# A change to a kernel

A Trainium2 kernel in raw Bass. Each change is traced through the code before it is run; then its result is given, and at the end why.

## The inputs

From the reference program:

~~~python
kernel_name = 'mk_sandwich_d2_jaxref_r8_4eff46'
~~~

The reference program's inputs, by name, type and shape:

~~~text
L0_attn_x: float32 [2, 512, 512]
L0_attn_codes_attn: int32 [4, 512, 512]
L0_attn_scales_attn: float32 [4, 512, 8]
L0_attn_codes_gu: int32 [2, 1792, 512]
L0_attn_scales_gu: float32 [2, 1792, 8]
L0_attn_codes_down: int32 [512, 1792]
L0_attn_scales_down: float32 [512, 28]
L0_attn_lora_A_h: float32 [6, 16, 512]
L0_attn_lora_A_down: float32 [16, 1792]
L0_attn_lora_B_attn: float32 [4, 512, 16]
L0_attn_lora_B_gu: float32 [2, 1792, 16]
L0_attn_lora_B_down: float32 [512, 16]
L0_ffn_W_base: float32 [512, 512]
L0_ffn_b_base: float32 [512]
L0_ffn_W_router: float32 [8, 512]
L0_ffn_b_router: float32 [8]
L0_ffn_lora_A: float32 [8, 512, 16]
L0_ffn_lora_B: float32 [8, 16, 512]
L1_attn_Wqkv: float32 [512, 544]
L1_attn_Wo: float32 [512, 512]
L1_ffn_W_gate: float32 [512, 8]
L1_ffn_b_gate: float32 [8]
L1_ffn_W_e: float32 [8, 512, 512]
L1_ffn_b_e: float32 [8, 512]
~~~

## The kernel

This version passes the check below. Parts that the changes do not touch are left out, as marked.

~~~python
from contextlib import ExitStack
import concourse.bass as bass
from concourse import mybir
F32 = mybir.dt.float32
F16 = mybir.dt.float16
BF16 = mybir.dt.bfloat16
I32 = mybir.dt.int32
U32 = mybir.dt.uint32
ALU = mybir.AluOpType
ACT = mybir.ActivationFunctionType
AX_X = mybir.AxisListType.X
P = 128
T = 1024
TT = T // P
D = 512
KC = D // P
HF = T // 512
INTER = 1792
OC = INTER // P
HEADS, HD = 32, 16
NE = 8
R = 16
WSCALE = 256.0
EPS = 1e-5
NEG = -1e30
# ... lines 26 to 29 left out
LA = {"qk": 0, "v": 512, "o": 1024, "gu": 1536, "down": 2048}
LA_N = 2048 + INTER
LB = {"qk": 0, "v": 512, "o": 1024, "gu": 1536, "down": 1536 + 2 * INTER}
LB_N = 2048 + 2 * INTER
N_ATTN, N_GU, N_DOWN = 8, 14, 7
N_HU = N_ATTN + N_GU + N_DOWN
def nf4_line(i, j):
    s = (NF4[j] - NF4[i]) / (j - i)
    return s, NF4[i] - s * i
POS = [nf4_line(8, 9), nf4_line(10, 11), nf4_line(12, 13), nf4_line(14, 15)]
MINUS = [tuple(-a for a in nf4_line(i, i + 1)) for i in (6, 4, 2, 0)]
class Ring:
    def __init__(self, sem, name, slots, keys):
        self.slots = slots
        self.n = len(slots)
        self.index = {k: i for i, k in enumerate(keys)}
        assert len(self.index) == len(keys)
        self.full_sems = [sem(f"{name}_full{s}") for s in range(self.n)]
        self.free_sems = [sem(f"{name}_free{s}") for s in range(self.n)]
    def at(self, key):
        return self.slots[self.index[key] % self.n]
    def full(self, key):
        return self.full_sems[self.index[key] % self.n]
    def free(self, key):
        return self.free_sems[self.index[key] % self.n]
    def wait_free(self, eng, key):
        use = self.index[key] // self.n
        if use:
            eng.wait_ge(self.free(key), use)
    def wait_full(self, eng, key):
        eng.wait_ge(self.full(key), self.index[key] // self.n + 1)
    def wait_read(self, eng, key):
        eng.wait_ge(self.free(key), self.index[key] // self.n + 1)
    def wait_all_free(self, eng):
        total = len(self.index)
        for s in range(self.n):
            uses = (total - s + self.n - 1) // self.n
            if uses:
                eng.wait_ge(self.free_sems[s], uses)
def sandwich(nc, I, out):
    ctx = ExitStack()
    with ctx:
        sems = {}
        def S(name):
            if name not in sems:
                sems[name] = ctx.enter_context(nc.semaphore(name))
            return sems[name]
        ARENA = 207 * 1024
        arena = ctx.enter_context(nc.sbuf_tensor("arena", [P, ARENA // 4], F32))
        K = 1024
        def at(offset, cols, dt=F32):
            size = cols * {F32: 4, I32: 4, U32: 4, F16: 2, BF16: 2}[dt]
            assert offset % 4 == 0 and size % 4 == 0 and offset + size <= ARENA, (offset, size)
            v = arena[:, offset // 4:(offset + size) // 4]
            return v if dt == F32 else v.bitcast(dt)
        def grid(offset, a, b, dt=F32):
            return at(offset, a * b, dt).rearrange("p (a b) -> p a b", a=a)
        X = grid(0, TT, D)
        M16 = [grid(0, KC, T, F16), grid(8 * K, KC, T, F16)]
        SG = grid(0, 4, 512)
        HFULL = grid(8 * K, 4, 512)
        XT = [grid(16 * K, KC, T, F16), grid(24 * K, KC, T, F16)]
        GUW = [[grid(o * K, KC, 512, F16) for o in halves_at]
               for halves_at in ((96, 100), (88, 92), (64, 68), (16, 20), (24, 28), (72, 100), (16, 20))]
        X1T = [grid(32 * K, KC, T, F16), grid(40 * K, KC, T, F16)]
        XN_A = grid(32 * K, 4, D)
        H16 = [grid(48 * K, OC, T, F16), grid(76 * K, OC, T, F16)]
        MW = [grid(48 * K, KC, D, F16), grid(52 * K, KC, D, F16)]
        OW = [grid(56 * K, KC, D, F16), grid(60 * K, KC, D, F16)]
        L32 = at(64 * K, LA_N + LB_N)
        DW = [grid(104 * K, OC, D, F16), grid(118 * K, OC, D, F16)]
        MSUM = grid(104 * K, KC, D)
        PB = grid(132 * K, 4, 1024)
        NB = grid(148 * K, 2, 1024)
        LN_ = grid(156 * K, 3, 1024)
        CODES = grid(168 * K, 2, 1024, I32)
        SC = grid(176 * K, 2, 1024)
        L16 = at(184 * K, LA_N + LB_N, F16)
        STAGE = [at(132 * K, 2048), at(140 * K, 2048)]
        PT4 = at(132 * K, 4096).rearrange("p (s h t) -> p s h t", s=2, h=4)
        XN_C = grid(132 * K, 2, D)
        YN_B = grid(136 * K, 2, D)
        XN_B = grid(148 * K, 2, D)
        YN = grid(152 * K, 2, D)
        OT = grid(148 * K, 2, D)
        STAGE_E = [at(156 * K, 2048), at(164 * K, 2048)]
        o = 156 * K
        BW = [grid(o, KC, D, F16), grid(o + 4 * K, KC, D, F16)]
        o += 8 * K
        QW = [grid(o, KC, D, F16), grid(o + 4 * K, KC, D, F16)]
        o += 8 * K
        WOW = [grid(o, KC, D, F16), grid(o + 4 * K, KC, D, F16)]
        o += 8 * K
        BE = at(o, NE * D, F16)
        o += 8 * K
        RN = NE + NE * R
        RW = [grid(o, KC, RN, F16), grid(o + KC * RN * 2, KC, RN, F16)]
        o += KC * RN * 4
        LBW = [at(o, D, F16), at(o + K, D, F16)]
        o += 2 * K
        BB = at(o, D, F16)
        o += K
        KW = [grid(o, KC, P, F16), grid(o + K, KC, P, F16)]
        o += 2 * K
        VW = [grid(o, KC, HD, F16), grid(o + KC * HD * 2, KC, HD, F16)]
        o += KC * HD * 4
        GW = [grid(o, KC, NE, F16), grid(o + KC * NE * 2, KC, NE, F16)]
        o += KC * NE * 4
        assert o <= 199 * K
        HWF = grid(o, 2, P)
        o += K
        RSB = grid(o + K, 2, RN)
        HWT = grid(o, 2, 2 * P, F16)
# ... lines 143 to 145 left out
        IDF = at(o, P)
# ... lines 147 to 149 left out
        ONES = at(o, P, F16)
        o += 2 * P
        IDB = at(o, P, BF16)
        o += 2 * P
        MASKQ = at(o, P, BF16)
        o += 2 * P
        MASKK = at(o, P, BF16)
        o += 2 * P
        SMALL = at(o, (ARENA - o) // 4)
        so = [0]
        def small(a, b=1):
            v = SMALL[:, so[0]:so[0] + a * b].rearrange("p (a b) -> p a b", a=a)
            so[0] += a * b
            return v
        norms = [(s, w) for s in "ABCD" for w in "xy"]
        slots = {k: 4 if k == ("A", "x") else 2 for k in norms}
        STAT = {k: small(slots[k], 6) for k in norms}
        MV = {k: small(slots[k], 2) for k in norms}
        SD = {k: small(slots[k], 1) for k in norms}
        RS = {k: small(slots[k], 1) for k in norms}
        NM = {k: small(slots[k], 1) for k in norms}
        EPSX = small(1, 1)[:, 0, :]
        EPSY = small(1, 1)[:, 0, :]
        RB = small(1, NE)[:, 0, :]
        GB = small(1, NE)[:, 0, :]
        INVK = small(1, NE)[:, 0, :]
        CUM = small(3, 4 + NE)
        ZB = small(6, NE)
        GS = small(TT, NE)
        LT = small(NE, NE)
        CMP = small(2, NE * NE)
        QX = [grid(32 * K + 32 * K * b, HEADS, 512, F16) for b in range(HF)]
        ATTN = grid(96 * K, TT, D)
        Q16 = [grid(112 * K, KC, T, F16), grid(120 * K, KC, T, F16)]
        K16 = [at(128 * K, T, F16), at(130 * K, T, F16)]
        KX = at(201 * K, T, F16)
        V1 = grid(152 * K, TT, 32)
        MX = grid(153 * K, TT, HEADS)
        MROW = at(154 * K, T, F16)
        RDEN = grid(128 * K, 2, 16)
        EW = [[grid((o + 4 * h) * K, KC, D, F16) for h in range(2)] for o in (112, 120, 32, 40, 48, 56, 64, 72)]
        YACC = grid(80 * K, 2, D)
        YE = grid(84 * K, 2, D)
        YZ = grid(88 * K, 2, D)
        psum = ctx.enter_context(nc.psum_tensor("psum", [P, 8, 512], F32))
        def banks(first, count, each=1):
            return [psum[:, i, :] if each == 1 else psum[:, i:i + each, :] for i in range(first, first + count * each, each)]
        j_hf = [(j, hf) for j in range(KC) for hf in range(HF)]
# ... lines 198 to 204 left out
        ring_b = Ring(S, "mix", banks(2, 4), range(TT))
        STEPS_B = TT + 6
        small_tiles = []
        for s in range(STEPS_B):
            small_tiles += [("TC", s - 6)] if 0 <= s - 6 < TT else []
            small_tiles += [("TB", s - 2), ("r", s - 2)] if 0 <= s - 2 < TT else []
            small_tiles += [("H", s - 3)] if 0 <= s - 3 < TT else []
        ring_s = Ring(S, "small", banks(6, 2), small_tiles)
        proj = [[("k", b)] + [("v", 4 * b + i) for i in range(4)] + [("q", j, b) for j in range(KC)] for b in range(HF)]
        ring_p = Ring(S, "proj", banks(0, 2), proj[0] + proj[1])
        proj_split = [key for p in proj for key in p if key[0] != "v"]
        proj_at = {TT + 2: proj[0][:5], TT + 3: proj[0][5:7], TT + 4: proj[0][7:]}
        max_tiles = []
        for tt in range(TT):
            max_tiles += [(tt, h) for h in range(HEADS)] + [(tt, "t")]
        ring_max = Ring(S, "max", banks(0, 2), max_tiles)
        score_tiles = [(b, hg, j, hp) for b in range(HF) for hg in range(8) for j in range(4) for hp in range(2)]
        ring_sc = Ring(S, "score", banks(2, 2, 2), score_tiles)
        groups = [(b, hg) for b in range(HF) for hg in range(8)]
        ring_pv = Ring(S, "pv", banks(6, 2), [k for g in groups for k in (("pv", *g), ("pt", *g))])
        STEPS_D = TT + 3
# ... lines 226 to 239 left out
        NW = len(pieces) - NE
        N_FIRST = 4
        def stage(i):
            if i >= NW:
                q = i - NW
                return STAGE_E[q % 2], S(f"stage_e{q % 2}"), q // 2 + 1, i - 2 if q >= 2 else None
            if i >= N_FIRST:
                return STAGE[1], S("stage1"), N_FIRST // 2 + i - N_FIRST + 1, i - 1
            return STAGE[i % 2], S(f"stage{i % 2}"), i // 2 + 1, i - 2 if i >= 2 else None
# ... lines 249 to 266 left out
        STEPS_A = N_HU + 2
        assert max(taken_at) < STEPS_A
        def two_tiles(i):
            return range(2 * i, 2 * i + 2) if 0 <= i < TT // 2 else ()
        def flat(v):
            return v.rearrange("p a b -> p (a b)") if len(v.shape) == 3 else v
        def cols(n):
            return n // 2, n % 2
        def hu_weight(n, half):
            if n < N_ATTN:
                m, kh = cols(n)
                return (OW if m == 3 else MW)[half][:, 2 * kh:2 * kh + 2, :]
            if n < N_ATTN + N_GU:
                c, kh = cols(n - N_ATTN)
                return GUW[c][half][:, 2 * kh:2 * kh + 2, :]
            j = 2 * (n - N_ATTN - N_GU)
            return DW[half][:, j:j + 2, :]
        def n_scale_dmas(n):
            return sum(2 if i >= N_ATTN + N_GU else 1 for i in range(n % 2, n + 1, 2))
        q_dram = [nc.dram_tensor(f"q_half{i}", (D, T), F16, kind="Internal").ap() for i in range(2)]
        k_dram = [nc.dram_tensor(f"k_half{i}", (HD, T), F16, kind="Internal").ap() for i in range(2)]
        m_dram = nc.dram_tensor("minus_max", (HEADS, T), F16, kind="Internal").ap()
# ... lines 289 to 338 left out
            def load_piece(i):
                name, src, n, _ = pieces[i]
                slot, loaded, _, previous = stage(i)
                if previous is None:
                    if i < NW:
                        sp.wait_ge(S("w_low"), N_HU - 4)
                else:
                    sp.wait_ge(S("piece"), previous + 1)
                sp.dma_start(slot[:, 0:n], src).then_inc(loaded, 16)
# ... lines 348 to 390 left out
            def scaled(n):
                pool.wait_ge(S("table"), n + 1)
                pool.wait_ge(S(f"scales{n % 2}"), 16 * n_scale_dmas(n))
                v = PB[:, n % 4, :].rearrange("p (k o) -> p k o", k=2)
                dst = MSUM[:, 2 * n:2 * n + 2, :] if n < 2 else v
                sc = SC[:, n % 2, :]
                s = sc.rearrange("p (k o) -> p k o", k=2) if n >= N_ATTN + N_GU else \
                    sc[:, 0:512].rearrange("p (a o) -> p a o", a=1).to_broadcast([P, 2, 512])
                nc.gpsimd.tensor_tensor(dst, v, s, ALU.mult).then_inc(S("scaled"), 1)
            def low(n):
                pool.wait_ge(S("w_high"), n - 3)
                nc.gpsimd.tensor_tensor(hu_weight(n, 1), PB[:, n % 4, :].rearrange("p (k o) -> p k o", k=2),
                                        hu_weight(n, 0), ALU.subtract).then_inc(S("w_low"), 1)
            n_low = [0]
            def lora_low(c_first, c_last):
                (a0, b0), (a1, b1) = c_first, c_last
                for p0, n_p, c0, c1 in ((32, 32, a0, a1), (96, 32, a0, a1), (64, 64, LA_N + b0, LA_N + b1)):
                    v16, v32 = L16[p0:p0 + n_p, c0:c1], L32[p0:p0 + n_p, c0:c1]
                    nc.gpsimd.tensor_tensor(v16, v32, v16, ALU.subtract).then_inc(S("lora_low"), 1)
                    n_low[0] += 1
                    pool.wait_ge(S("lora_low"), n_low[0])
# ... lines 412 to 444 left out
        def _(act):
            def ln_out(s, tt, src, eps, out_tile, sig):
                act.wait_ge(S(s + "y_stat"), 4 * tt + 2)
                nc.scalar.activation(SD[s, "y"][:, tt % 2, :], MV[s, "y"][:, tt % 2, 1:2], ACT.Sqrt, bias=eps).then_inc(S(s + "y_sd"), 1)
                act.wait_ge(S(s + "y_stat"), 4 * tt + 4)
                if tt >= 2:
                    act.wait_ge(S(s + "x_new"), tt - 1)
                nc.scalar.activation(out_tile, src, ACT.Identity, bias=NM[s, "y"][:, tt % 2, :],
                                     scale=RS[s, "y"][:, tt % 2, :]).then_inc(sig, 1)
            def ln_in_sd(s, tt):
                act.wait_ge(S(s + "x_stat"), 4 * tt + 2)
                nc.scalar.activation(SD[s, "x"][:, tt % 2, :], MV[s, "x"][:, tt % 2, 1:2], ACT.Sqrt, bias=EPS).then_inc(S(s + "x_sd"), 1)
            def ln_in(s, tt, xn, ring, key):
                act.wait_ge(S(s + "x_stat"), 4 * tt + 4)
                if tt >= 2:
                    ring.wait_full(act, key(tt - 2))
                nc.scalar.activation(xn[:, tt % 2, :], X[:, tt, :], ACT.Identity, bias=NM[s, "x"][:, tt % 2, :],
                                     scale=RS[s, "x"][:, tt % 2, :]).then_inc(S(s + "xn"), 1)
            def high(dst, src, scale, sig):
                nc.scalar.activation(dst, src, ACT.Copy, scale=scale).then_inc(sig, 1)
            def t_high(s, tt, ring, key):
                ring.wait_full(act, key)
                high(XT[0][:, :, P * tt:P * tt + P], ring.at(key).rearrange("p (k t) -> p k t", k=KC), 1.0, S(s + "t_high"))
# ... lines 468 to 537 left out
            def piece_high(i):
                name, src, n, dst = pieces[i]
                slot, loaded, count, _ = stage(i)
                act.wait_ge(loaded, 16 * count)
                d = flat(dst[0]) if isinstance(dst, list) else dst
                high(d, slot[:, 0:n], WSCALE, S("piece_high"))
            for i in range(N_FIRST):
                piece_high(i)
            def take_projection(key):
                ring_p.wait_full(act, key)
                if key[0] == "v":
                    if key[1] == 0:
                        act.wait_ge(S("v1_ones"), 2)
                    nc.scalar.activation(V1[:, key[1], 0:HD], ring_p.at(key)[:, 0:HD], ACT.Copy,
                                         scale=1 / WSCALE).then_inc(ring_p.free(key), 1)
                elif key[0] == "k":
                    high(K16[0][:, 512 * key[1]:512 * key[1] + 512], ring_p.at(key), HD ** -0.5 / WSCALE, S("proj_high"))
                else:
                    high(Q16[0][:, key[1], 512 * key[2]:512 * key[2] + 512], ring_p.at(key), 1 / WSCALE, S("proj_high"))
            for s in range(STEPS_B):
                if 0 <= s - 4 < TT:
                    t = s - 4
                    ring_s.wait_full(act, ("H", t))
                    high(HWT[:, t % 2, 0:P], ring_s.at(("H", t))[:, 0:P], 1.0, S("hw_high"))
                if 0 <= s - 6 < TT:
# ... lines 563 to 572 left out
                if 0 <= t < TT:
                    ring_b.wait_full(act, t)
                    ln_out("B", t, ring_b.at(t), EPS * WSCALE ** 2, YN_B[:, t % 2, :], ring_b.free(t))
                    ln_in_sd("C", t)
                    ln_in("C", t, XN_C, ring_s, lambda i: ("TC", i))
                if 0 <= s - 2 < TT:
                    t = s - 2
                    ring_s.wait_full(act, ("r", t))
                    if t >= 2:
                        act.wait_ge(S("hw"), t - 1)
                    nc.scalar.activation(RSB[:, t % 2, :], ring_s.at(("r", t))[:, 0:RN], ACT.Copy,
                                         scale=1 / WSCALE).then_inc(ring_s.free(("r", t)), 1)
                if 2 <= s < 2 + NW - N_FIRST:
                    piece_high(N_FIRST + s - 2)
                for key in proj_at.get(s, []):
                    take_projection(key)
            for key in proj[1]:
                take_projection(key)
            def minus_max(tt):
                ring_max.wait_full(act, (tt, "t"))
                nc.scalar.activation(MROW[0:HEADS, P * tt:P * tt + P], ring_max.at((tt, "t"))[0:HEADS, 0:P],
                                     ACT.Copy, scale=-1.0).then_inc(ring_max.free((tt, "t")), 1)
            def probs(b, hg, j):
                i = (b * 8 + hg) * 4 + j
                w = 512 - P * j
                if i >= 2:
                    pb, phg, pj = (i - 2) // 32, (i - 2) // 4 % 8, (i - 2) % 4
                    if pj == 3:
                        ring_pv.wait_full(act, ("pv", pb, phg))
                    else:
                        act.wait_ge(S("pv_done"), 3 * (pb * 8 + phg) + pj + 1)
                for hp in range(2):
                    ring_sc.wait_full(act, (b, hg, j, hp))
                    nc.scalar.activation(PT4[:, i % 2, 2 * hp:2 * hp + 2, 0:w], ring_sc.at((b, hg, j, hp))[:, :, 0:w],
                                         ACT.Exp).then_inc(ring_sc.free((b, hg, j, hp)), 1)
            for tt in range(4):
                minus_max(tt)
            for b in range(HF):
                for hg in range(8):
                    for j in range(4):
                        probs(b, hg, j)
                    if b == 1 and hg < NE - 2:
                        if hg == 0:
                            act.wait_ge(S("qk_out0"), 16 * (2 + 2 * KC))
                            act.wait_ge(S("qk_out1"), 16 * (2 + 2 * KC))
                        if hg == 2:
                            ring_sc.wait_full(act, (0, 7, 3, 1))
                        piece_high(NW + hg)
                    if b == 0 and hg % 2 == 1:
                        minus_max(4 + hg // 2)
            def a_high(tt):
                ring_tail.wait_full(act, ("aT", tt))
                high(XT[0][:, :, P * tt:P * tt + P], ring_tail.at(("aT", tt)).rearrange("p (k t) -> p k t", k=KC), 1.0, S("a_high"))
            def last_ln(tt):
                act.wait_ge(S("Dy_stat"), 4 * tt + 2)
                nc.scalar.activation(SD["D", "y"][:, tt % 2, :], MV["D", "y"][:, tt % 2, 1:2], ACT.Sqrt, bias=EPS).then_inc(S("Dy_sd"), 1)
                act.wait_ge(S("Dy_stat"), 4 * tt + 4)
                if tt >= 2:
                    act.wait_ge(S("Dx_new"), tt - 1)
                nc.scalar.activation(YZ[:, tt % 2, :], YACC[:, tt % 2, :], ACT.Identity, bias=NM["D", "y"][:, tt % 2, :],
                                     scale=RS["D", "y"][:, tt % 2, :]).then_inc(S("Dyn"), 1)
            for s in range(STEPS_D):
                if s < TT:
                    a_high(s)
                if s < 2:
                    if s == 0:
                        ring_sc.wait_full(act, (1, 7, 3, 1))
                    piece_high(NW + NE - 2 + s)
                if 0 <= s - 2 < TT:
                    t_high("D", s - 2, ring_tail, ("TD", s - 2))
                t = s - 1
# ... lines 644 to 649 left out
                for e in range(NE if t >= 0 else 0):
# ... lines 651 to 658 left out
                    nc.scalar.activation(YE[:, i % 2, :] if e else YACC[:, t % 2, :], ring_tail.at(("e", e, t)),
                                         ACT.Relu, scale=GS[:, t, e:e + 1]).then_inc(ring_tail.free(("e", e, t)), 1)
                    if e == 2 and t:
                        last_ln(t - 1)
            last_ln(TT - 1)
        @block.vector
        def _(dve):
            V = nc.vector
            def stats(s, w, tt, src):
                i = tt % 2
                done = S(s + w + "_stat")
                V.bn_stats(STAT[s, w][:, i, :], src).then_inc(done, 1)
                dve.wait_ge(done, 4 * tt + 1)
                V.bn_aggr(MV[s, w][:, i, :], STAT[s, w][:, i, :]).then_inc(done, 1)
                dve.wait_ge(S(s + w + "_sd"), tt + 1)
                V.reciprocal(RS[s, w][:, i, :], SD[s, w][:, i, :]).then_inc(done, 1)
                dve.wait_ge(done, 4 * tt + 3)
                V.scalar_tensor_tensor(out=NM[s, w][:, i, :], in0=MV[s, w][:, i, 0:1], scalar=-1.0, in1=RS[s, w][:, i, :],
                                       op0=ALU.mult, op1=ALU.mult).then_inc(done, 1)
            def add_residual(s, tt, yn):
                V.tensor_tensor(X[:, tt, :], X[:, tt, :], yn[:, tt % 2, :], ALU.add).then_inc(S(s + "x_new"), 1)
                dve.wait_ge(S(s + "x_new"), tt + 1)
            def low(dst, src, scale, hi, sig):
                V.scalar_tensor_tensor(out=dst, in0=src, scalar=scale, in1=hi, op0=ALU.mult,
                                       op1=ALU.subtract).then_inc(sig, 1)
            def t_low(s, tt, ring, key):
                cols_ = slice(P * tt, P * tt + P)
                dve.wait_ge(S(s + "t_high"), tt + 1)
                low(XT[1][:, :, cols_], ring.at(key).rearrange("p (k t) -> p k t", k=KC), 1.0,
                    XT[0][:, :, cols_], ring.free(key))
            V.memset(L32[:, LA_N:LA_N + LB_N], 0.0).then_inc(S("lora_zero_b"), 1)
            V.memset(CUM, 0.0).then_inc(S("cum_zero"), 1)
            def fold(n):
                for i in range(2, 8):
                    k = 6 * n + i - 2
                    acc = NB[:, n % 2, :] if i % 2 else PB[:, n % 4, :]
                    dve.wait_ge(S("line"), 8 * n + i + 1)
                    if i >= 4:
                        dve.wait_ge(S("fold"), k - 1)
                    V.tensor_tensor(acc, acc, LN_[:, k % 3, :], ALU.max).then_inc(S("fold"), 1)
                dve.wait_ge(S("fold"), 6 * n + 6)
                V.tensor_tensor(PB[:, n % 4, :], PB[:, n % 4, :], NB[:, n % 2, :], ALU.subtract).then_inc(S("table"), 1)
# ... lines 701 to 714 left out
            for n in range(STEPS_A):
# ... lines 716 to 721 left out
                for tt in two_tiles(n - 1):
# ... lines 723 to 726 left out
                    V.scalar_tensor_tensor(out=NM["A", "x"][:, i, :], in0=MV["A", "x"][:, i, 0:1], scalar=-1.0,
                                           in1=RS["A", "x"][:, i, :], op0=ALU.mult, op1=ALU.mult).then_inc(S("Ax_norm"), 1)
                for tt in two_tiles(n):
                    if tt % 4 == 0:
# ... lines 731 to 734 left out
                for kind, j, hf in taken_at.get(n, []):
# ... lines 736 to 744 left out
                    else:
# ... lines 746 to 750 left out
                        V.scalar_tensor_tensor(out=HFULL[:, i % 4, :], in0=ring_main.at(u), scalar=1 / WSCALE,
                                               in1=SG[:, i % 4, :], op0=ALU.mult, op1=ALU.mult).then_inc(ring_main.free(u), 1)
            def piece_low(i):
                name, src, n, dst = pieces[i]
                dve.wait_ge(S("piece_high"), i + 1)
                if isinstance(dst, list):
                    low(flat(dst[1]), stage(i)[0][:, 0:n], WSCALE, flat(dst[0]), S("piece"))
                else:
                    low(dst[32:64, :], stage(i)[0][32:64, 0:n], WSCALE, dst[32:64, :], S("piece"))
            for i in range(N_FIRST):
                piece_low(i)
            def split_projection(key):
                i = proj_split.index(key)
                dve.wait_ge(S("proj_high"), i + 1)
                if key[0] == "k":
                    c = slice(512 * key[1], 512 * key[1] + 512)
                    low(K16[1][:, c], ring_p.at(key), HD ** -0.5 / WSCALE, K16[0][:, c], ring_p.free(key))
                else:
                    c = slice(512 * key[2], 512 * key[2] + 512)
                    low(Q16[1][:, key[1], c], ring_p.at(key), 1 / WSCALE, Q16[0][:, key[1], c], ring_p.free(key))
            def sparsemax(t):
                z, zs, f, tau, w = (ZB[:, i, :] for i in range(5))
                count = [8 * t]
                def done(ins):
                    count[0] += 1
                    ins.then_inc(S("sparse"), 1)
                    dve.wait_ge(S("sparse"), count[0])
                ring_s.wait_read(dve, ("r", t))
                r = RSB[:, t % 2, :]
                if t == 0:
# ... lines 781 to 790 left out
                if t >= 2:
                    ring_s.wait_full(dve, ("H", t - 2))
                V.tensor_tensor(HWF[:, t % 2, :].rearrange("p (e r) -> p e r", e=NE),
                                r[:, NE:RN].rearrange("p (e r) -> p e r", e=NE),
                                w.rearrange("p (e a) -> p e a", a=1).to_broadcast([P, NE, R]), ALU.mult).then_inc(S("hw"), 1)
            dve.wait_ge(S("x_again0"), 16)
            dve.wait_ge(S("x_again1"), 16)
            for s in range(STEPS_B):
# ... lines 799 to 816 left out
                if 0 <= t < TT:
                    ring_b.wait_full(dve, t)
                    stats("B", "y", t, ring_b.at(t))
                    ring_b.wait_read(dve, t)
                    add_residual("B", t, YN_B)
                    stats("C", "x", t, X[:, t, :])
# ... lines 823 to 827 left out
                for key in proj_at.get(s, []):
                    if key[0] != "v":
                        split_projection(key)
            for key in proj[1]:
                if key[0] != "v":
                    split_projection(key)
            def row_max(tt, h):
                ring_max.wait_full(dve, (tt, h))
                V.tensor_reduce(MX[:, tt, h:h + 1], ring_max.at((tt, h))[:, 0:P * (tt % 4 + 1)], AX_X,
                                ALU.max).then_inc(ring_max.free((tt, h)), 1)
            def sums(b, hg):
                i = b * 8 + hg
                ring_pv.wait_full(dve, ("pv", b, hg))
                if i >= 2:
                    ring_pv.wait_full(dve, ("pt", *groups[i - 2]))
                V.tensor_copy(OT[:, i % 2, :], ring_pv.at(("pv", b, hg))).then_inc(ring_pv.free(("pv", b, hg)), 1)
            def divide(b, hg):
                i = b * 8 + hg
                ring_pv.wait_full(dve, ("pt", b, hg))
                pt = ring_pv.at(("pt", b, hg)).rearrange("p (g d) -> p g d", d=32)
                V.reciprocal(RDEN[:, i % 2, :].rearrange("p (g a) -> p g a", a=1), pt[:, :, HD:HD + 1]).then_inc(S("rden"), 1)
                dve.wait_ge(S("rden"), i + 1)
                for qt in range(4):
                    o_ = ATTN[:, 4 * b + qt, 64 * hg:64 * hg + 64].rearrange("p (h d) -> p h d", d=HD)
                    ins = V.tensor_tensor(o_, pt[:, 4 * qt:4 * qt + 4, 0:HD],
                                          RDEN[:, i % 2, 4 * qt:4 * qt + 4].rearrange("p (g a) -> p g a", a=1)
                                          .to_broadcast([P, 4, HD]), ALU.mult)
                    ins.then_inc(ring_pv.free(("pt", b, hg)) if qt == 3 else S("divided"), 1)
            for tt in range(4):
                for h in range(HEADS):
                    row_max(tt, h)
            for b in range(HF):
                for hg in range(8):
                    i = b * 8 + hg
# ... lines 862 to 868 left out
                    if i >= 2:
                        divide(*groups[i - 2])
                    if b == 1 and hg < NE - 2:
                        piece_low(NW + hg)
            sums(*groups[-1])
            divide(*groups[-2])
            divide(*groups[-1])
            def gate(tt):
                count = [6 * tt]
                def done(ins):
                    count[0] += 1
                    ins.then_inc(S("rank"), 1)
                    dve.wait_ge(S("rank"), count[0])
                z, rank = ZB[:, 5, :], ZB[:, 0, :]
                a, b_ = (CMP[:, i, :].rearrange("p (e j) -> p e j", e=NE) for i in range(2))
# ... lines 884 to 886 left out
                V.scalar_tensor_tensor(out=z, in0=ring_tail.at(("z", tt))[:, 0:NE], scalar=1 / WSCALE, in1=GB,
                                       op0=ALU.mult, op1=ALU.add).then_inc(ring_tail.free(("z", tt)), 1)
                ring_tail.wait_read(dve, ("z", tt))
                done(V.tensor_tensor(a, zj, ze, ALU.is_gt))
# ... lines 891 to 896 left out
            def last(tt):
                dve.wait_ge(S("acc"), (NE - 1) * (tt + 1))
                stats("D", "y", tt, YACC[:, tt % 2, :])
                dve.wait_ge(S("Dyn"), tt + 1)
                add_residual("D", tt, YZ)
            for s in range(STEPS_D):
# ... lines 903 to 905 left out
                    low(XT[1][:, :, cols_], ring_tail.at(("aT", s)).rearrange("p (k t) -> p k t", k=KC), 1.0,
                        XT[0][:, :, cols_], ring_tail.free(("aT", s)))
                if s < 2:
                    piece_low(NW + NE - 2 + s)
                if 0 <= s - 2 < TT:
                    t_low("D", s - 2, ring_tail, ("TD", s - 2))
                t = s - 1
# ... lines 913 to 934 left out
        def _(pe):
            mm = nc.tensor.matmul
            def transposes(ring, key, src):
                ring.wait_free(pe, key)
                for k in range(KC):
                    ins = nc.tensor.transpose(ring.at(key)[:, P * k:P * k + P], src[:, P * k:P * k + P], IDF)
                ins.then_inc(ring.full(key), 1)
            def product(dst, lhs, rhs, more=()):
                pairs = [(l[a], r[b]) for l, r in zip(lhs, rhs) for a, b in ((0, 0), (0, 1), (1, 0))]
                pairs += list(more)
                for i, (l, r) in enumerate(pairs):
                    ins = mm(dst, l, r, start=(i == 0), stop=(i == len(pairs) - 1))
                return ins
            def halves(w, k, c):
                return w[0][:, k, c], w[1][:, k, c]
# ... lines 950 to 969 left out
            def weights_ready(n):
                if waited["w"] < n - 3:
                    waited["w"] = n - 3
                    pe.wait_ge(S("w_low"), n - 3)
# ... lines 974 to 1016 left out
            def project(key):
                ring_p.wait_free(pe, key)
                if key[0] == "v":
                    dst, w, x = ring_p.at(key)[:, 0:HD], (VW, slice(0, HD)), slice(P * key[1], P * key[1] + P)
                elif key[0] == "k":
                    dst, w, x = ring_p.at(key), (KW, slice(0, P)), slice(512 * key[1], 512 * key[1] + 512)
                else:
                    dst, w, x = ring_p.at(key), (QW, slice(P * key[1], P * key[1] + P)), slice(512 * key[2], 512 * key[2] + 512)
                ws = [halves(w[0], k, w[1]) for k in range(KC)]
                xs = [halves(XT, k, x) for k in range(KC)]
                lhs, rhs = (xs, ws) if key[0] == "v" else (ws, xs)
                product(dst, lhs, rhs).then_inc(ring_p.full(key), 1)
            for s in range(STEPS_B):
# ... lines 1030 to 1048 left out
                if 0 <= t < TT:
                    tile = slice(P * t, P * t + P)
                    if t == 0:
                        pe.wait_ge(S("piece"), N_FIRST)
                    ring_s.wait_read(pe, ("TB", t))
                    ring_s.wait_free(pe, ("r", t))
                    product(ring_s.at(("r", t))[:, 0:RN], [halves(XT, k, tile) for k in range(KC)],
                            [halves(RW, k, slice(0, RN)) for k in range(KC)]).then_inc(ring_s.full(("r", t)), 1)
                    ring_b.wait_free(pe, t)
                    dst = ring_b.at(t)
                    i = 0
# ... lines 1060 to 1065 left out
                if 0 <= t < TT:
                    pe.wait_ge(S("hw"), t + 1)
                    ring_s.wait_free(pe, ("H", t))
                    nc.tensor.transpose(ring_s.at(("H", t))[:, 0:P], HWF[:, t % 2, :], IDF).then_inc(ring_s.full(("H", t)), 1)
                t = s - 4
                if 0 <= t < TT:
                    ring_s.wait_read(pe, ("H", t))
                    dst = ring_b.at(t)
                    hi, lo = HWT[:, t % 2, 0:P], HWT[:, t % 2, P:2 * P]
                    mm(dst, hi, LBW[0], start=False, stop=False)
                    mm(dst, hi, LBW[1], start=False, stop=False)
                    mm(dst, lo, LBW[0], start=False, stop=True).then_inc(ring_b.full(t), 1)
                if s in proj_at:
                    if s == TT + 2:
                        ring_d.wait_all_free(pe)
                        pe.wait_ge(S("piece"), NW)
                        for t in range(4):
                            ring_s.wait_read(pe, ("TC", t))
                    for key in proj_at[s]:
                        project(key)
            ring_b.wait_all_free(pe)
            ring_s.wait_all_free(pe)
            for key in proj[1]:
                project(key)
            ring_p.wait_all_free(pe)
            def max_scores(tt, h):
                b, qt = tt // 4, tt % 4
                key = (tt, h)
                w = P * (qt + 1)
                ring_max.wait_free(pe, key)
                q = QX[b][:, h, P * qt:P * qt + P]
                mm(ring_max.at(key)[:, 0:w], q, KX[:, 512 * b:512 * b + w], start=True, stop=True)
                mm(ring_max.at(key)[:, w - P:w], IDB, MASKQ, start=False, stop=True,
                   skip_group_check=True).then_inc(ring_max.full(key), 1)
            def max_transpose(tt):
                key = (tt, "t")
                for h in (HEADS - 2, HEADS - 1):
                    ring_max.wait_read(pe, (tt, h))
                ring_max.wait_free(pe, key)
                nc.tensor.transpose(ring_max.at(key)[0:HEADS, 0:P], MX[:, tt, :], IDF).then_inc(ring_max.full(key), 1)
            def score(b, hg, j):
                w = 512 - P * j
                for hp in range(2):
                    key = (b, hg, j, hp)
                    ring_sc.wait_free(pe, key)
                    for i in range(2):
                        h = 4 * hg + 2 * hp + i
                        dst = ring_sc.at(key)[:, i, :]
                        mm(dst[:, 0:w], KX[:, 512 * b + P * j:512 * b + P * j + P], QX[b][:, h, P * j:512], start=True, stop=True)
                        ins = mm(dst[:, 0:P], IDB, MASKK, start=False, stop=True, skip_group_check=True)
                    ins.then_inc(ring_sc.full(key), 1)
            def weigh(b, hg, j):
                i = (b * 8 + hg) * 4 + j
                w = 512 - P * j
                key = ("pv", b, hg)
                if j == 0:
                    ring_pv.wait_free(pe, key)
                for hp in range(2):
                    ring_sc.wait_read(pe, (b, hg, j, hp))
                for h in range(4):
                    ins = mm(ring_pv.at(key)[32 * h:32 * h + 32, P * j:512], V1[:, 4 * b + j, :], PT4[:, i % 2, h, 0:w],
                             start=(j == 0), stop=(j == 3), skip_group_check=True)
                    if h == 3:
                        ins.then_inc(ring_pv.full(key) if j == 3 else S("pv_done"), 1)
            def turn(b, hg):
                key = ("pt", b, hg)
                i = b * 8 + hg
                ring_pv.wait_free(pe, key)
                ring_pv.wait_read(pe, ("pv", b, hg))
                for qt in range(4):
                    ins = nc.tensor.transpose(ring_pv.at(key)[:, P * qt:P * qt + P], OT[:, i % 2, P * qt:P * qt + P], IDF)
                ins.then_inc(ring_pv.full(key), 1)
            pe.wait_ge(S("masks"), 3)
            pe.wait_ge(S("qx0"), 16 * (2 + 4 + 4 * KC))
            for tt in range(4):
                for h in range(HEADS):
                    max_scores(tt, h)
                max_transpose(tt)
            pe.wait_ge(S("qx1"), 16 * (1 + 4 + 4 * KC))
            for b in range(HF):
                if b == 0:
                    pe.wait_ge(S("m_in0"), 64)
                else:
                    pe.wait_ge(S("m_in1"), 64)
                for hg in range(8):
                    for j in range(4):
                        if b == 0:
# ... lines 1153 to 1162 left out
                        turn(*groups[b * 8 + hg - 1])
            weigh(HF - 1, 7, 3)
            turn(HF - 1, 7)
            ring_max.wait_all_free(pe)
            ring_sc.wait_all_free(pe)
            ring_pv.wait_all_free(pe)
            for s in range(STEPS_D):
                if s < TT:
# ... lines 1171 to 1176 left out
                if t == 0:
                    pe.wait_ge(S("piece"), NW + NE)
                for e in range(NE if t >= 0 else 0):
                    key = ("e", e, t)
                    ring_tail.wait_free(pe, key)
                    product(ring_tail.at(key), [halves(XT, k, slice(P * t, P * t + P)) for k in range(KC)],
                            [halves(EW[e], k, slice(0, D)) for k in range(KC)],
                            [(ONES, BE[:, D * e:D * e + D])]).then_inc(ring_tail.full(key), 1)
                t = s - 2
                if 0 <= t < TT:
# ... lines 1187 to 1189 left out
                    product(ring_tail.at(key)[:, 0:NE], [halves(XT, k, slice(P * t, P * t + P)) for k in range(KC)],
                            [halves(GW, k, slice(0, NE)) for k in range(KC)]).then_inc(ring_tail.full(key), 1)
                t = s
                if t < TT:
# ... lines 1194 to 1196 left out
                    product(ring_tail.at(key), [halves(XT, k, slice(P * t, P * t + P)) for k in range(KC)],
                            [halves(WOW, k, slice(0, D)) for k in range(KC)]).then_inc(ring_tail.full(key), 1)
def broadcast(src, n):
    if len(src.shape) == 1:
        src = src.rearrange("(a o) -> a o", a=1)
    rows, width = src.shape
    return bass.AP(tensor=src.tensor, offset=src.offset, ap=[list(src.ap[0]), [0, n], list(src.ap[1])])
def repeat(src, n):
    return bass.AP(tensor=src.tensor, offset=src.offset, ap=[[0, n], list(src.ap[0]), list(src.ap[1])])
def kernel(**inputs):
# ... lines 1207 to 1211 left out
    def rows(w):
        return w[perm].reshape(KC, P, -1).transpose(1, 0, 2).reshape(P, -1)
    def plain_rows(w):
        return w.reshape(-1, P, w.shape[-1]).transpose(1, 0, 2).reshape(P, -1)
    def bias_rows(b):
        t = np.zeros((P, b.shape[-1]), np.float32)
        t[0] = t[32] = b
        return t
# ... lines 1220 to 1226 left out
    A, B = a["L0_attn_lora_A_h"], a["L0_attn_lora_B_attn"]
# ... lines 1228 to 1240 left out
    alibi_k[0] = alibi_k[3] = np.tile(pos, HF)
# ... lines 1242 to 1244 left out
    data = {
# ... lines 1246 to 1260 left out
        "w_q": rows(wqkv[:, :D]), "w_k": rows(np.tile(wqkv[:, D:D + HD], (1, NE))), "w_v": rows(wqkv[:, D + HD:]),
# ... lines 1262 to 1266 left out
        "ones_rows": ones_rows, "inv_k": np.tile((1.0 / np.arange(1, NE + 1)).astype(np.float32), (P, 1)),
        "before": np.tile(np.tril(np.ones((NE, NE), np.float32), -1).reshape(1, -1), (P, 1)),
# ... lines 1269 to 1272 left out
    for name, v in data.items():
        arrays[f"in_{name}"] = np.ascontiguousarray(v)
        handles[name] = nc.dram_tensor(f"in_{name}", arrays[f"in_{name}"].shape, mybir.dt.from_np(v.dtype), kind="ExternalInput").ap()
    out = nc.dram_tensor("out", (P, TT, D), F32, kind="ExternalOutput").ap()
# ... lines 1277 to 1283 left out
~~~

## The check

Each version is built for the chip and then run in the instruction-level simulator with its race detector on. The run must end, and the outputs must be finite and agree with the reference within bounds. A version can fail by a data race, a semaphore race, a deadlock, NaN or inf, wrong values, a read of memory that it has not written, or a refusal by the build. The simulator fills memory that was never written with NaN and refuses most reads of bytes that still belong to an earlier tile.

## Change 1, to the kernel above

~~~diff
--- before.py
+++ after.py
@@ -213,13 +213,16 @@
         proj = [[("k", b)] + [("v", 4 * b + i) for i in range(4)] + [("q", j, b) for j in range(KC)] for b in range(HF)]
         ring_p = Ring(S, "proj", banks(0, 2), proj[0] + proj[1])
         proj_split = [key for p in proj for key in p if key[0] != "v"]
-        proj_at = {TT + 2: proj[0][:5], TT + 3: proj[0][5:7], TT + 4: proj[0][7:]}
+        proj_at = {TT + 2: proj[0]}
         max_tiles = []
         for tt in range(TT):
             max_tiles += [(tt, h) for h in range(HEADS)] + [(tt, "t")]
-        ring_max = Ring(S, "max", banks(0, 2), max_tiles)
-        score_tiles = [(b, hg, j, hp) for b in range(HF) for hg in range(8) for j in range(4) for hp in range(2)]
-        ring_sc = Ring(S, "score", banks(2, 2, 2), score_tiles)
+        ring_max = Ring(S, "max", banks(4, 2), max_tiles)
+        score_tiles = [[(b, hg, j, hp) for hg in range(8) for j in range(4) for hp in range(2)] for b in range(HF)]
+        ring_sc = [Ring(S, "score0", banks(0, 2, 2), score_tiles[0]), Ring(S, "score1", banks(0, 3, 2), score_tiles[1])]
+        N_BETWEEN = 8
+        between = [(i // HEADS, i % HEADS) for i in range(N_BETWEEN * len(proj[1]))]
+        alone = [(tt, h) for tt in range(4) for h in range(HEADS)][len(between):]
         groups = [(b, hg) for b in range(HF) for hg in range(8)]
         ring_pv = Ring(S, "pv", banks(6, 2), [k for g in groups for k in (("pv", *g), ("pt", *g))])
         STEPS_D = TT + 3
@@ -586,12 +589,15 @@
                     piece_high(N_FIRST + s - 2)
                 for key in proj_at.get(s, []):
                     take_projection(key)
-            for key in proj[1]:
-                take_projection(key)
             def minus_max(tt):
                 ring_max.wait_full(act, (tt, "t"))
                 nc.scalar.activation(MROW[0:HEADS, P * tt:P * tt + P], ring_max.at((tt, "t"))[0:HEADS, 0:P],
                                      ACT.Copy, scale=-1.0).then_inc(ring_max.free((tt, "t")), 1)
+            for i, key in enumerate(proj[1]):
+                take_projection(key)
+                for tt, h in between[N_BETWEEN * i:N_BETWEEN * (i + 1)]:
+                    if h == HEADS - 1:
+                        minus_max(tt)
             def probs(b, hg, j):
                 i = (b * 8 + hg) * 4 + j
                 w = 512 - P * j
@@ -602,22 +608,16 @@
                     else:
                         act.wait_ge(S("pv_done"), 3 * (pb * 8 + phg) + pj + 1)
                 for hp in range(2):
-                    ring_sc.wait_full(act, (b, hg, j, hp))
-                    nc.scalar.activation(PT4[:, i % 2, 2 * hp:2 * hp + 2, 0:w], ring_sc.at((b, hg, j, hp))[:, :, 0:w],
-                                         ACT.Exp).then_inc(ring_sc.free((b, hg, j, hp)), 1)
-            for tt in range(4):
-                minus_max(tt)
+                    ring_sc[b].wait_full(act, (b, hg, j, hp))
+                    nc.scalar.activation(PT4[:, i % 2, 2 * hp:2 * hp + 2, 0:w], ring_sc[b].at((b, hg, j, hp))[:, :, 0:w],
+                                         ACT.Exp).then_inc(ring_sc[b].free((b, hg, j, hp)), 1)
+            for tt, h in alone:
+                if h == HEADS - 1:
+                    minus_max(tt)
             for b in range(HF):
                 for hg in range(8):
                     for j in range(4):
                         probs(b, hg, j)
-                    if b == 1 and hg < NE - 2:
-                        if hg == 0:
-                            act.wait_ge(S("qk_out0"), 16 * (2 + 2 * KC))
-                            act.wait_ge(S("qk_out1"), 16 * (2 + 2 * KC))
-                        if hg == 2:
-                            ring_sc.wait_full(act, (0, 7, 3, 1))
-                        piece_high(NW + hg)
                     if b == 0 and hg % 2 == 1:
                         minus_max(4 + hg // 2)
             def a_high(tt):
@@ -634,10 +634,6 @@
             for s in range(STEPS_D):
                 if s < TT:
                     a_high(s)
-                if s < 2:
-                    if s == 0:
-                        ring_sc.wait_full(act, (1, 7, 3, 1))
-                    piece_high(NW + NE - 2 + s)
                 if 0 <= s - 2 < TT:
                     t_high("D", s - 2, ring_tail, ("TD", s - 2))
                 t = s - 1
@@ -757,6 +753,19 @@
                     low(flat(dst[1]), stage(i)[0][:, 0:n], WSCALE, flat(dst[0]), S("piece"))
                 else:
                     low(dst[32:64, :], stage(i)[0][32:64, 0:n], WSCALE, dst[32:64, :], S("piece"))
+            def split_expert(e):
+                slot, loaded, count, _ = stage(NW + e)
+                dve.wait_ge(loaded, 16 * count)
+                if e == 0:
+                    dve.wait_ge(S("qk_out0"), 16 * (2 + 2 * KC))
+                    dve.wait_ge(S("qk_out1"), 16 * (2 + 2 * KC))
+                if e == 2:
+                    ring_sc[0].wait_full(dve, (0, 7, 3, 1))
+                if e == NE - 2:
+                    ring_sc[1].wait_full(dve, (1, 7, 3, 1))
+                V.tensor_scalar(flat(EW[e][0]), slot, WSCALE, None, ALU.mult).then_inc(S("expert_high"), 1)
+                dve.wait_ge(S("expert_high"), e + 1)
+                low(flat(EW[e][1]), slot, WSCALE, flat(EW[e][0]), S("piece"))
             for i in range(N_FIRST):
                 piece_low(i)
             def split_projection(key):
@@ -828,13 +837,15 @@
                 for key in proj_at.get(s, []):
                     if key[0] != "v":
                         split_projection(key)
-            for key in proj[1]:
-                if key[0] != "v":
-                    split_projection(key)
             def row_max(tt, h):
                 ring_max.wait_full(dve, (tt, h))
                 V.tensor_reduce(MX[:, tt, h:h + 1], ring_max.at((tt, h))[:, 0:P * (tt % 4 + 1)], AX_X,
                                 ALU.max).then_inc(ring_max.free((tt, h)), 1)
+            for i, key in enumerate(proj[1]):
+                if key[0] != "v":
+                    split_projection(key)
+                for t in between[N_BETWEEN * i:N_BETWEEN * (i + 1)]:
+                    row_max(*t)
             def sums(b, hg):
                 i = b * 8 + hg
                 ring_pv.wait_full(dve, ("pv", b, hg))
@@ -853,9 +864,8 @@
                                           RDEN[:, i % 2, 4 * qt:4 * qt + 4].rearrange("p (g a) -> p g a", a=1)
                                           .to_broadcast([P, 4, HD]), ALU.mult)
                     ins.then_inc(ring_pv.free(("pt", b, hg)) if qt == 3 else S("divided"), 1)
-            for tt in range(4):
-                for h in range(HEADS):
-                    row_max(tt, h)
+            for t in alone:
+                row_max(*t)
             for b in range(HF):
                 for hg in range(8):
                     i = b * 8 + hg
@@ -869,7 +879,7 @@
                     if i >= 2:
                         divide(*groups[i - 2])
                     if b == 1 and hg < NE - 2:
-                        piece_low(NW + hg)
+                        split_expert(hg)
             sums(*groups[-1])
             divide(*groups[-2])
             divide(*groups[-1])
@@ -906,7 +916,7 @@
                     low(XT[1][:, :, cols_], ring_tail.at(("aT", s)).rearrange("p (k t) -> p k t", k=KC), 1.0,
                         XT[0][:, :, cols_], ring_tail.free(("aT", s)))
                 if s < 2:
-                    piece_low(NW + NE - 2 + s)
+                    split_expert(NE - 2 + s)
                 if 0 <= s - 2 < TT:
                     t_low("D", s - 2, ring_tail, ("TD", s - 2))
                 t = s - 1
@@ -1083,11 +1093,6 @@
                             ring_s.wait_read(pe, ("TC", t))
                     for key in proj_at[s]:
                         project(key)
-            ring_b.wait_all_free(pe)
-            ring_s.wait_all_free(pe)
-            for key in proj[1]:
-                project(key)
-            ring_p.wait_all_free(pe)
             def max_scores(tt, h):
                 b, qt = tt // 4, tt % 4
                 key = (tt, h)
@@ -1107,13 +1112,13 @@
                 w = 512 - P * j
                 for hp in range(2):
                     key = (b, hg, j, hp)
-                    ring_sc.wait_free(pe, key)
+                    ring_sc[b].wait_free(pe, key)
                     for i in range(2):
                         h = 4 * hg + 2 * hp + i
-                        dst = ring_sc.at(key)[:, i, :]
+                        dst = ring_sc[b].at(key)[:, i, :]
                         mm(dst[:, 0:w], KX[:, 512 * b + P * j:512 * b + P * j + P], QX[b][:, h, P * j:512], start=True, stop=True)
                         ins = mm(dst[:, 0:P], IDB, MASKK, start=False, stop=True, skip_group_check=True)
-                    ins.then_inc(ring_sc.full(key), 1)
+                    ins.then_inc(ring_sc[b].full(key), 1)
             def weigh(b, hg, j):
                 i = (b * 8 + hg) * 4 + j
                 w = 512 - P * j
@@ -1121,7 +1126,7 @@
                 if j == 0:
                     ring_pv.wait_free(pe, key)
                 for hp in range(2):
-                    ring_sc.wait_read(pe, (b, hg, j, hp))
+                    ring_sc[b].wait_read(pe, (b, hg, j, hp))
                 for h in range(4):
                     ins = mm(ring_pv.at(key)[32 * h:32 * h + 32, P * j:512], V1[:, 4 * b + j, :], PT4[:, i % 2, h, 0:w],
                              start=(j == 0), stop=(j == 3), skip_group_check=True)
@@ -1135,18 +1140,30 @@
                 for qt in range(4):
                     ins = nc.tensor.transpose(ring_pv.at(key)[:, P * qt:P * qt + P], OT[:, i % 2, P * qt:P * qt + P], IDF)
                 ins.then_inc(ring_pv.full(key), 1)
-            pe.wait_ge(S("masks"), 3)
-            pe.wait_ge(S("qx0"), 16 * (2 + 4 + 4 * KC))
-            for tt in range(4):
-                for h in range(HEADS):
+            ring_b.wait_all_free(pe)
+            for t in range(4, TT):
+                ring_s.wait_read(pe, ("TC", t))
+            for i, key in enumerate(proj[1]):
+                project(key)
+                if i == 0:
+                    pe.wait_ge(S("masks"), 3)
+                    pe.wait_ge(S("qx0"), 16 * (2 + 4 + 4 * KC))
+                for tt, h in between[N_BETWEEN * i:N_BETWEEN * (i + 1)]:
                     max_scores(tt, h)
-                max_transpose(tt)
+                    if h == HEADS - 1:
+                        max_transpose(tt)
+            for tt, h in alone:
+                max_scores(tt, h)
+                if h == HEADS - 1:
+                    max_transpose(tt)
+            ring_p.wait_all_free(pe)
+            ring_s.wait_all_free(pe)
             pe.wait_ge(S("qx1"), 16 * (1 + 4 + 4 * KC))
             for b in range(HF):
-                if b == 0:
-                    pe.wait_ge(S("m_in0"), 64)
-                else:
-                    pe.wait_ge(S("m_in1"), 64)
+                pe.wait_ge(S(f"m_in{b}"), 64)
+                if b:
+                    ring_sc[0].wait_all_free(pe)
+                    ring_max.wait_all_free(pe)
                 for hg in range(8):
                     for j in range(4):
                         if b == 0:
@@ -1163,8 +1180,7 @@
                         turn(*groups[b * 8 + hg - 1])
             weigh(HF - 1, 7, 3)
             turn(HF - 1, 7)
-            ring_max.wait_all_free(pe)
-            ring_sc.wait_all_free(pe)
+            ring_sc[1].wait_all_free(pe)
             ring_pv.wait_all_free(pe)
             for s in range(STEPS_D):
                 if s < TT:
~~~

### Trace

1. Hunks in order.
 - `proj_at`: all nine half-0 projections are now at step 10.
 - `ring_max`: banks 0-1 to 4-5.
 - `ring_sc`: a list, score0 on pairs {0,1},{2,3}, score1 on {0,1},{2,3},{4,5}.
 - `between`/`alone`: a split of the first 128 max tiles.
 - ACT: half-1 projections interleaved with `minus_max`; expert `piece_high` calls removed.
 - DVE: new `split_expert` with `expert_high`; `row_max` interleaved.
 - PE: `ring_b`, `ring_s`, `ring_p`, `masks`, `qx0` waits moved; frees of score0 and max awaited at b=1; tail waits for score1.

2. Tile order. `proj[1]` has 1+4+4 = 9 keys, so `between` holds 72 tiles: (0,0)..(1,31), then (2,0)..(2,7). `alone` starts at (2,8) and ends at (3,31). Trip i=0 takes h 0-7 of tt 0; i=3 ends with (0,31) and a transpose; i=7 ends with (1,31); i=8 takes (2,0..7). PE, DVE and ACT use the same lists. Ring indices are 33*tt+h, with "t" at 33*tt+32, so PE's order matches `max_tiles` exactly, the transpose falling before (tt+1,0).

3. Can the interleave lock? Trip i=3: PE issues project(v2), then scores 24..31, each waiting for a DVE free. DVE skips the v key and reads them. For i=5 (q0), DVE waits `proj_high`, which ACT raises after `ring_p.wait_full`; PE issued that product first. `max_transpose(0)` waits for reads of (0,30) and (0,31), both from DVE, and ACT's `minus_max(0)` needs only that transpose. PE's next projection into a used slot waits on ACT or DVE work already supplied. No cycle appears.

4. `MX` before the transpose: the waits on h=30 and h=31 cover both slots, whose counts include all earlier tiles in the ring. `MX` (153K) and `MROW` (154-156K) lie on `YN`. Each `row_max` follows the DVE residual work of the B steps in DVE order, and `MROW` is written after a PE transpose that waited for DVE. The lines with `YN`'s last users are left out; `V1`, on the same `YN` slot as `MX`, is already written in step 10.

5. Nine projections at step 10. XT columns 0-511 come from TC tiles 0..3, issued at steps 6..9, and `ring_s.wait_read(pe, ("TC", t))` for t 0..3 precedes them. `S("piece") >= NW` covers QW. Destination Q16 is 112-128K, over DW; `ring_d.wait_all_free(pe)` precedes the products, so the stage A readers of DW are finished. PE's later projections in the step wait on `ring_p` frees; ACT and DVE reach them after step-10 work whose PE producers were issued before the projection block, as far as the printed order shows. The deferred steps 11-13 of PE do wait for work that lies after those takes, but PE issues all nine products before those steps, so the takes do not wait on them.

6. Bank handover to max tiles. Banks 4-5 belonged to `ring_b` (2-5). `ring_b.wait_all_free(pe)` stands before the first half-1 product. Its free is raised by ACT's `ln_out`, which waited `y_stat >= 4*tt+2`, hence after DVE's `bn_stats` read the bank. Both readers are therefore finished. Max on 4-5 and projection on 0-1 share no bank.

7. `ring_s` is now awaited only for TC 4..7 before half-1 products. These frees are raised by `t_low` after `t_high`, so XT[0] and XT[1] columns 512-1023 are complete. Banks 6-7 are next used by `ring_pv`, and `ring_s.wait_all_free(pe)` precedes that. Closed.

8. Moved `qx0` and `masks` waits now follow project(("k",1)). Does `qx0` depend on later half-1 projections? Its count is 16*(2+4+16) = 352, and the half-0 sources were all produced in step 10. The SP lines are left out, so its queue order is not visible. QX[0] is 32-64K and does not touch XT (16-32K), KW, VW or QW, so its loading does not destroy projection operands.

9. Score0 on banks 0-3: `ring_p.wait_all_free(pe)` and the earlier `ring_b` wait precede the first score. Concurrent max tiles for tt 4..7 stay on 4-5. No shared bank.

10. At b=1 PE waits `ring_sc[0].wait_all_free`: 64 tiles, 32 per slot. ACT's last `probs(0,7,3)` has i=31 and waits for pair 29, `pv_done` >= 3*7+1+1 = 23, from weigh(0,7,1). The final `weigh(HF-1,7,3)` after the loop indicates a lag of one, so weigh(0,7,2) is already issued before b=1. That wait can be met. The loop body itself is partly left out.

11. `ring_max.wait_all_free`: 264 tiles, 132 per slot. The last is (7,"t"), freed by `minus_max(7)` on ACT after probs(0,7,3). `m_in1`, waited first, carries the same maxima, and this adds no later producer. Banks 4-5 are then clean for score1's third slot, index 2.

12. Ring keys: `score`, `weigh` and `probs` all select `ring_sc[b]` by their own b, so weigh(0,7,3), issued during b=1, waits on score0. Score1 has 64 tiles over 3 slots: 22, 21, 21 uses. `uses = (64-s+2)//3` gives 22, 21, 21. Right.

13. `split_expert` destinations. e=0,1: 112-128K, Q16; `qk_out0` and `qk_out1` are waited. e=2..5: 32-64K, QX[0]; DVE waits score0's (0,7,3,1), index 63, slot 1, count 32. MATMULs complete in program order (the Trainium skill's TensorE page), so all QX[0] readers, the early max products included, are done. e=6,7: 64-80K, QX[1]; wait on (1,7,3,1), index 63, slot 0, count 22, the last score. Max tiles on QX[1] were issued in b=0. All covered.

14. Operands: `V.tensor_scalar(flat(EW[e][0]), slot, WSCALE, None, ALU.mult)` reads fp32 [P,2048] in SBUF and writes fp16 of 2048 elements, legal on VectorE. The following `low` reads the high half; VectorE's page warns that a same-engine read after write needs a semaphore, and `dve.wait_ge(S("expert_high"), e + 1)` provides it. Its two SBUF inputs start at partition 0.

15. Staging reuse: `load_piece` waits `piece >= previous+1`, raised by `low`, which is ordered after the high conversion; both reads of the slot are finished. The `loaded` wait moved with the conversion: 16*count, for e=0 16, e=2 32, e=7 64. The first two stages overlie BW and QW; SP's guard for them is left out and untouched. PE waits `piece >= NW + NE`, which `split_expert` brings up by 8.

16. Removed ACT waits: `piece_high` is now raised only NW times; its printed waiter, `piece_low`, is called only below NW. ACT no longer touches EW or staging there, so its removed `qk_out` waits protected nothing else printed. DVE's wait for e=6 comes after all sums and divides, when scores are issued.

17. The tail: `ring_sc[1]` and `ring_pv` all free, score0 and max already freed at b=1, so `ring_tail` may take any bank. Semaphores grow by 4+6-4 for scores plus one; the total cannot be formed here.

18. Weighing: no printed line gives a fault. Riskiest is score1's use of banks 4-5 after max tiles, closed by `ring_max.wait_all_free(pe)`; next is the earlier `qx0` wait, whose SP side is unseen. The forecast is a pass.

Verdict before the run: it passes the check (chance of passing: 86 in 100).

### Result

The version passed the check.

## Why change 1 passed

A near version deadlocked:

~~~text
DeadlockException: Deadlock detected!
simulate(): machine quiescent with 64 timeline(s) still parked — deadlock:
  core 0 I-10295: parked on SemWait { wait: SyncWait { sync_type: semaphore, id: 96, ant_name: Some("barrier_Pool_Activation_PE_DVE_SP_gather"), wait_mode: sem_ge_imm, wait_value: Some(4), wait_reg: None }, receive_overhead_ns: 8 }
  core 0 I-1689: parked on SemWait { wait: SyncWait { sync_type: semaphore, id: 128, ant_name: Some("proj_full0"), wait_mode: sem_ge_imm, wait_value: Some(8), wait_reg: None }, receive_overhead_ns: 8 }
[cut]
~~~

From that version to this one:

~~~diff
--- before.py
+++ after.py
@@ -590,10 +590,13 @@
                 for key in proj_at.get(s, []):
                     take_projection(key)
-            for key in proj[1]:
-                take_projection(key)
             def minus_max(tt):
                 ring_max.wait_full(act, (tt, "t"))
                 nc.scalar.activation(MROW[0:HEADS, P * tt:P * tt + P], ring_max.at((tt, "t"))[0:HEADS, 0:P],
                                      ACT.Copy, scale=-1.0).then_inc(ring_max.free((tt, "t")), 1)
+            for i, key in enumerate(proj[1]):
+                take_projection(key)
+                for tt, h in between[N_BETWEEN * i:N_BETWEEN * (i + 1)]:
+                    if h == HEADS - 1:
+                        minus_max(tt)
             def probs(b, hg, j):
                 i = (b * 8 + hg) * 4 + j
@@ -609,6 +612,7 @@
                     nc.scalar.activation(PT4[:, i % 2, 2 * hp:2 * hp + 2, 0:w], ring_sc[b].at((b, hg, j, hp))[:, :, 0:w],
                                          ACT.Exp).then_inc(ring_sc[b].free((b, hg, j, hp)), 1)
-            for tt in range(4):
-                minus_max(tt)
+            for tt, h in alone:
+                if h == HEADS - 1:
+                    minus_max(tt)
             for b in range(HF):
                 for hg in range(8):
~~~

The easiest place to break is a max tile that reuses the slot of a transpose. Tile (0,"t") has index 32 in `max_tiles`, slot 0 of two. Tile (1,1) has index 34, the same slot, so PE's `ring_max.wait_free` there needs free0 >= 17, and the 17th free comes only from ACT's `minus_max(0)`. PE issues (1,0) to (1,7) in trip i=4 of `proj[1]`, before it issues `("q", 0, 1)` in trip i=5.

The passing ACT loop calls `minus_max(tt)` straight after the projection of trip i=3, so PE gets past (1,1).

In the near version ACT ran `for key in proj[1]: take_projection(key)` to the end and only then called `minus_max`. The message fits: `proj_full0` awaited at 8 is index 14 of `ring_p`, slot 0, which is `proj[1][5]`, `("q", 0, 1)`. By the code that wait is ACT's; the message does not name the engine. PE is likely parked at (1,1), since its own line is cut. ACT waits for a product behind PE's wait, and PE waits for a free behind ACT's.

The deciding rule comes from the code: each engine issues in its written order, so a wait for work that lies behind its partner's wait must not precede the increment that the partner needs to go on.

On a chip. No chip run of this version is shown, and a pass in the simulator leaves that open.

The trace in hindsight. The forecast was right. Steps 2 and 3 decided it: the lists agree on all three engines and `minus_max(0)` needs only its transpose. Step 3 never recounted that (1,1) reuses the slot of (0,"t"), which is the fault of the near version, and the last step ranked other places as riskiest. One step is false: step 3 says "project(v2)" for trip i=3, where `proj[1][3]` is `("v", 6)`. The pass settles, for the simulator, the doubts over the SP order behind `qx0` in step 8 and the semaphore total in step 17. Steps 4, 5, 8, 10 and 15 leaned in part on left-out lines.

To carry over. When work of one ring is interleaved with another's on the issuing engine, check that each consumer frees slots in the same interleaved order, above all the odd tile that a different engine frees.
